# A change to a kernel

A Trainium2 kernel in raw Bass. Each change is traced through the code before it is run; then its result is given, and at the end why.

## The inputs

The reference program's inputs, by name, type and shape:

~~~text
x: float32 [16, 512, 128]
adj: float32 [512, 512]
L0_gnn_alpha_train: float32 [512]
L0_gnn_w: float32 [128, 128]
L0_gnn_d: float32 [128]
L0_gnn_fc_in_w: float32 [128, 128]
L0_gnn_fc_in_b: float32 [128]
L1_gnn_W1: float32 [128, 128]
L1_gnn_b1: float32 [128]
L1_gnn_W2: float32 [128, 128]
L1_gnn_b2: float32 [128]
~~~

## The kernel

This version passes the check below. Parts that the changes do not touch are left out, as marked.

~~~python
import math
import numpy as np
import concourse.bass as bass
from concourse import mybir
from contextlib import ExitStack
F32 = mybir.dt.float32
ALU = mybir.AluOpType
ACT = mybir.ActivationFunctionType
AX = mybir.AxisListType
P = 128
N = 512
T = N // P
# ... lines 13 to 30 left out
SPARK = 1e-16
# ... lines 32 to 35 left out
def shape_constants():
# ... lines 37 to 44 left out
    return {
# ... lines 46 to 48 left out
        "c_iota": np.broadcast_to(np.arange(N)[None], (P, N)),
# ... lines 50 to 55 left out
        "c_eye": np.broadcast_to(np.stack([np.eye(LEAF), np.eye(LEAF)[::-1]]).reshape(1, 2 * LEAF * LEAF), (P, 2 * LEAF * LEAF)),
    }
class Chain:
    def __init__(self, eng, sem):
        self.eng, self.sem, self.n = eng, sem, 0
# ... lines 61 to 63 left out
    def post(self, ins):
        ins.then_inc(self.sem, 1)
        self.n += 1
    def sync(self):
        self.eng.wait_ge(self.sem, self.n)
    def mark(self, ins):
        self.post(ins)
        return self.n
    def wait(self, number):
        self.eng.wait_ge(self.sem, number)
# ... lines 74 to 80 left out
def wide(ap, n):
    return ap.unsqueeze(2).broadcast_to([ap.shape[0], ap.shape[1], n])
def eig_gnn(nc, x, adj, alpha, w, d, fcw, fcb, W1, b1, W2, b2, consts, out, stop=99):
    ctx = ExitStack()
    with ctx:
        def sb(name, shape):
            return ctx.enter_context(nc.sbuf_tensor(name, shape, F32))
        def sem(name):
            return ctx.enter_context(nc.semaphore(name))
        ps = [ctx.enter_context(nc.psum_tensor(f"ps{i}", [P, N], F32)) for i in range(8)]
        ident = sb("ident", [P, P + 1])
# ... lines 92 to 98 left out
        lower = sb("lower", [P, P])
        before = sb("before", [P, T, N])
# ... lines 101 to 111 left out
        fcw_s = sb("fcw_s", [P, D])
        W1s = sb("W1s", [P, D])
        W2s = sb("W2s", [P, D])
        wT = sb("wT", [P, D])
# ... lines 116 to 122 stand in the diff
        UR = sb("UR", [P, 2 * T * N])
        U = UR[:, 0:T * N].rearrange("p (t n) -> p t n", t=T)
        m3 = UR[:, T * N:2 * T * N].rearrange("p (t n) -> p t n", t=T)
        pairs = UR[:, :].rearrange("p (t n s) -> p t n s", t=T, s=2)
        flat = UR[:, :].rearrange("p (t m) -> p t m", t=T)
# ... lines 128 to 133 left out
        small = sb("small", [P, 64])
# ... lines 135 to 170 left out
        inverse_roots_row_ready = sem("inverse_roots_row_ready")
        pairs_zeroed = sem("pairs_zeroed")
        x_ready = sem("x_ready")
        row_ready = sem("row_ready")
# ... lines 175 to 181 stand in the diff
        t_ready = sem("t_ready")
        beta_ready = sem("beta_ready")
        u1_ready = sem("u1_ready")
        u_ready = sem("u_ready")
        y_done = sem("y_done")
# ... lines 187 to 191 left out
        z_ready = sem("z_ready")
# ... lines 193 to 200 left out
        householder_chain = sem("householder_chain")
# ... lines 202 to 231 left out
        constants_ready = sem("constants_ready")
# ... lines 233 to 309 left out
        def window(b, j):
            wl = max(b, P)
            w0 = j * P // wl * wl
            return slice(w0, w0 + wl)
        def while_leaves_left(eng, more, ready, sweep, after=None):
# ... lines 315 to 317 left out
            with eng.Fori(0, CHUNKS):
                eng.reg_load(left, more[0:1, 0:1].bitcast(mybir.dt.int32))
                with eng.If_ne(left, 0):
                    with eng.Fori(0, SWEEPS):
                        sweep()
                    if after:
                        after()
                    take(eng, ready)
        NOTE = small[:, 23:24]
        S0, RN, Q, RQ, HK, RB, SG, GT, GZ, INVB, NINVB, U1, TMP, P0, BETAQ, RB0, HAL = (small[:, i:i + 1] for i in range(17))
# ... lines 328 to 334 stand in the diff
        def tiles_on(k):
            return slice((k + 1) // P, T)
        def window_of(k):
            tp = (k + 1) // P
            return tp, T - tp, (k + 1) % P
        def panels():
            for kb in range(PANEL, N - 1, PANEL):
                tp, n_on, pp = window_of(kb)
                if kb + 3 + n_on < N - 1:
                    yield kb, tp, n_on
        first_pair, current = [0] * N, [0] * N
        for i, (kb, tp, n_on) in enumerate(panels()):
            for k in range(kb + 3 + n_on, N):
                first_pair[k], current[k] = kb, (i + 1) % 2
        panel_at = {kb: (i, tp, n_on) for i, (kb, tp, n_on) in enumerate(panels())}
# ... lines 350 to 354 left out
        def column_of(k, tiles, s):
            return pairs[:, tiles, k, s]
# ... lines 357 to 360 left out
        powers = [ident[:, 0:P]] + [h[:, (i // 4), 3 * N + (i % 4) * P:3 * N + (i % 4 + 1) * P] for i in range(STEPS)]
# ... lines 362 to 374 left out
        def _(sp):
            sp.dma_start(m1[:, :, :], adj.rearrange("(j p) n -> p j n", p=P)).then_inc(adj_loaded, 16)
            sp.dma_start(ident[:, :], consts["c_ident"]).then_inc(tables_loaded, 16)
            sp.dma_start(lower[:, :], consts["c_lower"]).then_inc(tables_loaded, 16)
# ... lines 379 to 419 left out
        def _(pe):
# ... lines 421 to 440 left out
            def euler():
# ... lines 442 to 455 left out
                pe.wait_ge(constants_ready, 2)
                pe.wait_ge(euler_stored, n - 1)
                nc.tensor.transpose(ps[6 + n % 2][:, tile(0)], wmat[:, :], ident[:, 0:P])
                nc.tensor.transpose(ps[6 + n % 2][:, tile(1)], fcw_s[:, :], ident[:, 0:P]).then_inc(euler_ready, 1)
# ... lines 460 to 463 left out
                nc.tensor.matmul(ps[6 + n % 2][:, tile(0)], ident[:, 0:P], cI[:, :], start=False, stop=True).then_inc(euler_ready, 1)
# ... lines 465 to 505 left out
                for j in range(T):
                    last = nc.tensor.transpose(ps[6 + n % 2][0:STEPS + 1, tile(j)], ones_chain[:, j, :], ident[:, 0:P])
# ... lines 508 to 512 left out
                nc.tensor.transpose(ps[6 + n % 2][0:STEPS + 1, tile(0)], offset_cols, ident[:, 0:P]).then_inc(euler_ready, 1)
# ... lines 514 to 523 left out
                for grp in range(4):
                    cols = slice(grp * N, (grp + 1) * N)
                    for i in range(4):
                        b = grp * 4 + i
                        pe.wait_ge(euler_stored, n - 1)
                        for j in range(T):
                            last = nc.tensor.transpose(ps[6 + n % 2][:, tile(j)], xs[:, j, b * D:(b + 1) * D], ident[:, 0:P])
# ... lines 531 to 545 left out
                    for third in (2, 1, 0):
                        for m in range(T):
# ... lines 548 to 553 left out
                            if third == 0:
                                nc.tensor.matmul(ps[6 + n % 2][:, :].rearrange("p (b d) -> p b d", b=4), ident[:, 0:P],
                                                 offset_field[:, m:m + 1, :].broadcast_to([P, 4, D]), start=False, stop=False)
# ... lines 557 to 559 left out
                                                            start=(third == 2 and r == 0), stop=(r == STEP3 - 1 and (third == 2 or i == 3)))
                                if i < 3:
                                    yield
                            last.then_inc(euler_ready, 1)
                            n += 1
# ... lines 565 to 579 stand in the diff
                final = k == N - 2
                x_of = lambda j: pairs[:, j, k, 1:2]
                one = ident[:, pp:pp + 1]
                over = lambda col: col.broadcast_to([P, P])
                def pivot_row():
                    if npend:
                        pe.wait_ge(r_ready, k)
                        nc.tensor.matmul(ps[4][:, 0:2 * npend], over(one), flat[:, tp, 2 * first:2 * k],
                                         start=True, stop=True).then_inc(pivot_row_ready, 1)
                if n_on == 1:
                    reflected_product(k - 1)
                pe.wait_ge(x_ready, k + 1)
                if n_on > 1:
# ... lines 593 to 606 stand in the diff
                            pe.wait_ge(panel_added, adds_done)
                        nc.tensor.matmul(ps[3][:, 0:1], mats[current[k]][:, tp, tp * P:(tp + 1) * P], x_of(tp),
                                         start=True, stop=True).then_inc(y0_ready, 1)
                    pivot_row()
                for _ in range(euler_units(k)):
                    next(state, None)
                stage = panel_stage(k)
                if stage:
# ... lines 615 to 617 left out
                    if step < 2:
# ... lines 619 to 622 left out
                        else:
                            pe.wait_ge(r_ready, k)
                            for j in range(t0, T):
                                last = nc.tensor.transpose(ps[5][0:2 * PANEL, j * P:(j + 1) * P],
                                                           flat[:, j, 2 * (kb - PANEL):2 * kb], ident[:, 0:P])
# ... lines 628 to 637 left out
                if final:
# ... lines 639 to 643 left out
                else:
                    pe.wait_ge(y_done, k + 1)
                    nc.tensor.matmul(ps[3][:, 8:10], over(y[:, 0:1]), flat[:, tp, 2 * k + 1:2 * k + 3],
                                     start=True, stop=True).then_inc(cy_ready, 1)
            for _ in state:
                pass
            pe.wait_ge(diagonal_ready, 1)
            nc.tensor.matmul(ps[0][:, 0:1], ident[:, 0:1].broadcast_to([P, P]), small[:, 40:41], start=True, stop=True)
            for j in range(T):
                at = slice(max(j * P, 1), (j + 1) * P)
# ... lines 654 to 669 left out
            for li, b in enumerate(LEVELS):
                final = b == N
# ... lines 672 to 679 left out
                for w0, wl, js in windows(b):
                    win = slice(w0, w0 + wl)
                    for j in js:
                        nc.tensor.matmul(ps[0][:, win], split[:, 3, j:j + 1].broadcast_to([P, P]), perm16[:, j, win],
                                         start=(j == js[0]), stop=(j == js[-1]))
                    for half in range(2):
                        for part in range(NPART):
                            for j in js:
                                last = nc.tensor.matmul(
                                    ps[2 + half][:, win],
                                    split[:, part, half * T + j:half * T + j + 1].broadcast_to([P, P]),
# ... lines 691 to 701 left out
                for w0, wl, js in windows(b):
                    for i in js:
                        for r in js:
                            last = nc.tensor.transpose(ps[i][:, r * P:(r + 1) * P], m2[:, r, i * P:(i + 1) * P],
                                                       ident[:, 0:P])
                last.then_inc(basis_transposed, 1)
                pe.wait_ge(coefficients_ready, li + 1)
                for w0, wl, js in windows(b):
                    for i in js:
                        for j in js:
                            last = nc.tensor.transpose(ps[4 + i][:, j * P:(j + 1) * P], m1[:, j, i * P:(i + 1) * P],
                                                       ident[:, 0:P])
# ... lines 714 to 716 left out
                for w0, wl, js in windows(b):
                    win = slice(w0, w0 + wl)
                    for j in js:
                        for i in js:
                            lhs, rhs = (m3, A) if final else (A, m3)
# ... lines 722 to 732 left out
            for grp in range(T):
                for j in range(T):
                    last = nc.tensor.transpose(ps[grp][:, j * P:(j + 1) * P], U[:, j, grp * P:(grp + 1) * P],
                                               ident[:, 0:P])
            last.then_inc(u_transposed, 1)
            with pe.Fori(0, INV):
                take(pe, couplings_ready)
                for grp in range(T):
                    o = slice(grp * P, (grp + 1) * P)
# ... lines 742 to 745 left out
                for grp in range(T):
                    o = slice(grp * P, (grp + 1) * P)
# ... lines 748 to 767 left out
            for i in range(T):
                for j in range(T):
                    last = nc.tensor.transpose(ps[i][:, j * P:(j + 1) * P], Vt[:, j, i * P:(i + 1) * P], ident[:, 0:P])
# ... lines 771 to 795 left out
            for n in range(T * 4):
                m, grp = n // 4, n % 4
                if n >= 2:
                    pe.wait_ge(back_stored, n - 1)
                for j in range(T):
                    last = nc.tensor.matmul(ps[6 + n % 2][:, :], A[:, j, m * P:(m + 1) * P],
                                            h[:, j, grp * N:(grp + 1) * N], start=(j == 0), stop=(j == T - 1))
# ... lines 803 to 820 stand in the diff
                pool.wait_ge(gate_ready, 1)
                yield
                for j in range(T):
                    mine = slice(j * P, (j + 1) * P)
                    z.post(ts(Mrow[:, j, :], m1[:, j, :], c4[:, 14, j:j + 1], None, ALU.mult))
                    z(ts(offset_field[:, j, :], ident[:, 0:P], c4[:, 15, j:j + 1], None, ALU.mult))
# ... lines 827 to 830 left out
                for _ in range(32):
# ... lines 832 to 837 left out
                        z(tt(terms[j], terms[j], cI[:, :], ALU.add))
                        yield
                nc.gpsimd.tensor_copy(small[:, 41:42], ones[:, 0:1]).then_inc(terms_ready, 1)
                yield
# ... lines 842 to 854 stand in the diff
                if k >= 4:
                    next(setup, None)
                if k % PANEL == PANEL - 1:
                    z.restart()
            z.restart()
# ... lines 860 to 866 stand in the diff
            cos_r, nsin_r = rots[:, 1, :], rots[:, 2, :]
            over_rows = lambda v: v.unsqueeze(1).broadcast_to([NL, LEAF, LEAF])
            def products():
                z.post(tt(zcos[:, :, :], Zr[:, :, :], over_rows(cos_r), ALU.mult))
# ... lines 871 to 889 left out
        def _(act):
# ... lines 891 to 898 left out
            nc.scalar.activation(c4[:, 13, :], al4[:, :], ACT.Exp, scale=-1.0).then_inc(gate_exp_ready, 1)
            act.wait_ge(degrees_ready, 1)
            nc.scalar.activation(c4[:, 9, :], c4[:, 8, :], ACT.Sqrt).then_inc(degree_roots_ready, 1)
            def euler():
                n = 0
                tile = lambda m: slice(m * P, (m + 1) * P)
                for m in range(T):
                    yield
                    act.wait_ge(euler_ready, n + 1)
                    nc.scalar.activation(Mt[:, m, :], ps[6 + n % 2][:, :], ACT.Copy).then_inc(euler_stored, 1)
# ... lines 909 to 911 left out
                nc.scalar.activation(wT[:, :], ps[6 + n % 2][:, tile(0)], ACT.Copy)
                nc.scalar.activation(fcwT[:, :], ps[6 + n % 2][:, tile(1)], ACT.Copy)
                nc.scalar.activation(wTd[:, :], ps[6 + n % 2][:, tile(0)], ACT.Copy, scale=dcol[:, 0:1]).then_inc(euler_stored, 1)
                n += 1
                yield
                for i in range(1, STEPS + 1):
                    act.wait_ge(euler_ready, n + 1)
                    nc.scalar.activation(powers[i], ps[6 + n % 2][:, tile(0)], ACT.Copy, scale=DT if i == 1 else 1.0).then_inc(euler_stored, 1)
                    n += 1
                    yield
                for half in range(2):
                    act.wait_ge(euler_ready, n + 1)
                    for i in range(4):
                        j = STEPS - (half * 4 + i + 1)
                        last = nc.scalar.activation(terms[j], ps[6 + n % 2][:, tile(i)], ACT.Copy, scale=float(BINOMIAL[STEPS][j]))
# ... lines 927 to 930 left out
                nc.scalar.activation(offset_cols, ps[6 + n % 2][:, 0:STEPS + 1], ACT.Copy).then_inc(euler_stored, 1)
                n += 1
                yield
                for after_it in (M2t, M3t):
                    for m in range(T):
# ... lines 936 to 938 left out
                        nc.scalar.activation(after_it[:, m, :], ps[6 + n % 2][:, :], ACT.Copy).then_inc(euler_stored, 1)
                        n += 1
                        yield
                for at, width in ((1, 1), (2, 1), (3, 3), (6, 3)):
# ... lines 943 to 945 left out
                    nc.scalar.activation(ones_chain[:, :, at:at + width], ps[6 + n % 2][:, 0:T * width].rearrange("p (t v) -> p t v", t=T),
                                         ACT.Copy).then_inc(euler_stored, 1)
# ... lines 948 to 950 left out
                nc.scalar.activation(ones_rows, ps[6 + n % 2][0:STEPS + 1, :], ACT.Copy).then_inc(euler_stored, 1)
# ... lines 952 to 954 left out
                nc.scalar.activation(offset_rows, ps[6 + n % 2][0:STEPS + 1, tile(0)], ACT.Copy).then_inc(euler_stored, 1)
# ... lines 956 to 958 left out
                nc.scalar.activation(offset_field, ps[6 + n % 2][:, :].rearrange("p (t n) -> p t n", t=T), ACT.Copy).then_inc(euler_stored, 1)
                n += 1
                yield
                for grp in range(4):
                    cols = slice(grp * N, (grp + 1) * N)
                    for i in range(4):
                        for r in range(STEP3):
                            for _ in range(T - 1 if r else 1):
                                yield
                            act.wait_ge(euler_ready, n + 1)
                            nc.scalar.activation(Zt[r][i], ps[6 + n % 2][:, :], ACT.Copy).then_inc(euler_stored, 1)
                            n += 1
                            yield
                    for third in (2, 1, 0):
                        for m in range(T):
                            for _ in range(3 if third == 2 else 7):
                                yield
                            act.wait_ge(euler_ready, n + 1)
                            nc.scalar.activation(middle[:, m, :] if third == 1 else h[:, m, cols], ps[6 + n % 2][:, :],
                                                 ACT.Copy).then_inc(euler_stored, 1)
                            n += 1
# ... lines 980 to 988 stand in the diff
                final = k == N - 2
                below = lower[:, pp:pp + 1]
                if n_on > 1:
# ... lines 992 to 1000 stand in the diff
                    nc.scalar.activation(NA, ps[2][:, 2 * npend - 2:2 * npend + 3], ACT.Copy).then_inc(root_ready, 1)
# ... lines 1002 to 1031 stand in the diff
                for _ in range(euler_units(k)):
                    next(state, None)
                stage = panel_stage(k)
                if stage:
                    kb, step, index, t0, n0 = stage
                    if step < 2 + n0:
                        panel_inputs += 1
                    if step < 2:
                        act.wait_ge(panel_ready, panel_inputs)
                        nc.scalar.activation(panel_rows[step][:, kb if step else t0 * P:N], ps[5][0:2 * PANEL, kb if step else t0 * P:N],
                                             ACT.Copy).then_inc(panel_copied, 1)
            for _ in state:
# ... lines 1044 to 1061 left out
            for li, b in enumerate(LEVELS):
# ... lines 1063 to 1065 left out
                for i in range(T):
                    win = window(b, i)
                    last = nc.scalar.activation(m3[:, i, win], ps[i][:, win], ACT.Copy)
# ... lines 1069 to 1072 left out
                for i in range(T):
                    win = window(b, i)
                    last = nc.scalar.activation(A[:, i, win], ps[4 + i][:, win], ACT.Copy)
                last.then_inc(coefficients_t_stored, 1)
                act.wait_ge(new_vectors_ready, li + 1)
                for j in range(T):
                    win = window(b, j)
                    last = nc.scalar.activation(Vt[:, j, win], ps[j][:, win], ACT.Copy)
# ... lines 1081 to 1084 left out
            for grp in range(T):
                last = nc.scalar.activation(m2[:, grp, :], ps[grp][:, :], ACT.Copy)
            last.then_inc(u_transposed_stored, 1)
            for n in range(T):
                act.wait_ge(uv_ready, n + 1)
                nc.scalar.activation(WX1, ps[0][:, :], ACT.Copy).then_inc(uv_stored, 1)
                act.wait_ge(wuv_ready, n + 1)
                nc.scalar.activation(WX2, ps[1][:, :], ACT.Copy).then_inc(wuv_stored, 1)
            act.wait_ge(vectors_transposed, 1)
            for i in range(T):
                last = nc.scalar.activation(A[:, i, :], ps[i][:, :], ACT.Copy)
            last.then_inc(vectors_t_stored, 1)
            for n in range(B):
# ... lines 1098 to 1100 left out
                nc.scalar.activation(hid[n % 2], ps[2 + n % 2][:, :], ACT.Relu, bias=b1col[:, 0:1]).then_inc(hidden_stored, 1)
            layernorm_scalar(T)
        @block.vector
        def _(dve):
# ... lines 1105 to 1112 left out
            for j in range(T):
                c.post(stt(out=junk[:, j * P:(j + 1) * P], in0=m1[:, j, j * P:(j + 1) * P], scalar=1.0,
                           in1=ident[:, 0:P], op0=ALU.mult, op1=ALU.mult, accum_out=dg[:, j:j + 1]))
# ... lines 1116 to 1119 left out
            c(ts(pos, deg, 0.0, None, ALU.is_gt))
            ts(dmx, deg, TINY, None, ALU.max).then_inc(degrees_ready, 1)
            dve.wait_ge(degree_roots_ready, 1)
            c(nc.vector.reciprocal(dis, dsq))
# ... lines 1124 to 1133 left out
            for m in range(T):
                dve.wait_ge(adj_transposed, m + 1)
                c.post(tt(A[:, m, :], ps[1 + m][:, :], m1[:, m, :], ALU.add))
            c.sync()
            dve.wait_ge(inverse_roots_row_ready, 1)
            for j in range(T):
                c.post(stt(out=A[:, j, :], in0=A[:, j, :], scalar=half[:, j:j + 1],
                           in1=ps[0][:, :], op0=ALU.mult, op1=ALU.mult))
            c.sync()
            for j in range(T):
                c.post(stt(out=A[:, j, j * P:(j + 1) * P], in0=ident[:, 0:P],
                           scalar=dd[:, j:j + 1], in1=A[:, j, j * P:(j + 1) * P],
                           op0=ALU.mult, op1=ALU.add))
            c.sync()
            h_ = Chain(dve, householder_chain)
            dve.wait_ge(pairs_zeroed, 1)
# ... lines 1150 to 1156 stand in the diff
                if n_on == 1:
                    return h_.mark(stt(out=space[:, 0:2 * npend].rearrange("p (l s) -> p l s", s=2),
                                       in0=pairs[:, T - 1, first:first + npend, :], scalar=1.0, in1=swapped,
                                       op0=ALU.mult, op1=ALU.mult, accum_out=out[:, 0:1]))
                mine = space[:, 0:n_on * 2 * npend]
                h_(tt(mine.rearrange("p (t l s) -> p t l s", t=n_on, s=2), pairs[:, tiles, first:first + npend, :],
                      swapped.unsqueeze(1).broadcast_to([P, n_on, npend, 2]), ALU.mult))
                return h_.mark(nc.vector.tensor_reduce(out[:, 0:n_on], mine.rearrange("p (t l) -> p t l", t=n_on), AX.X, ALU.add))
            def next_reflected(k):
                tp, n_on, pp = window_of(k)
                on, here = slice(tp, T), slice(0, n_on)
                first, npend = first_pair[k], k - first_pair[k]
                mat = mats[current[k]]
                a1 = AH[:, on, k]
                if npend:
                    dve.wait_ge(pivot_row_ready, k)
                    h_.wait(corrections(acorr, on, n_on, first, npend, ps[4], am[:, 192:384]))
                    h_(tt(a1, mat[:, on, k + 1], acorr[:, here], ALU.add))
                else:
                    h_(nc.vector.tensor_copy(a1, mat[:, on, k + 1]))
                if k == N - 2:
                    return
# ... lines 1179 to 1186 stand in the diff
            narrow_from = next(k for k in range(N) if window_of(k)[1] == 1)
            state = {"panel": 0, "added": 0}
            def householder(k):
                tp, n_on, pp = window_of(k)
                on, here = slice(tp, T), slice(0, n_on)
                first, npend = first_pair[k], k - first_pair[k]
                mat = mats[current[k]]
                wide_now = n_on > 1
                final = k == N - 2
                x_now, u_now = column_of(k, on, 1), column_of(k, on, 0)
# ... lines 1197 to 1203 stand in the diff
                stage = panel_stage(k)
                if stage:
                    kb, step, index, t0, n0 = stage
                    if step < 2 + n0:
# ... lines 1208 to 1215 left out
                if wide_now:
                    w = slice(k + 1, N)
                    dve.wait_ge(row_ready, k + 1)
                    for i in range(n_on):
                        h_.post(stt(out=scratch[i][:, w], in0=mat[:, tp + i, w], scalar=1.0, in1=ps[0][:, w],
                                    op0=ALU.mult, op1=ALU.mult, accum_out=y0[:, i:i + 1]))
                if k:
                    dve.wait_ge(s_ready, k)
                    has_hk = h_.mark(ts(HK, ps[1][:, 0:1], RQ, -0.5, ALU.mult, ALU.mult))
                dve.wait_ge(root_ready, 2 * k + 1)
                inverse = h_.mark(nc.vector.reciprocal(RB0, S0))
                dve.wait_ge(root_ready, 2 * k + 2)
                if k:
                    tb, nb, _ = window_of(k - 1)
                    h_.wait(has_hk)
                    has_fix = h_.mark(stt(out=ps[2][:, 2 * npend - 1:2 * npend], in0=NA[:, 0:1], scalar=HK, in1=NA[:, 1:2],
                                          op0=ALU.mult, op1=ALU.add))
                    if nb == 1:
                        dve.wait_ge(u_ready, k)
                    stt(out=column_of(k - 1, slice(tb, T), 1), in0=column_of(k - 1, slice(tb, T), 0), scalar=HK,
                        in1=column_of(k - 1, slice(tb, T), 1), op0=ALU.mult, op1=ALU.add).then_inc(r_ready, 1)
                h_.wait(inverse)
                has_rn = h_.mark(stt(out=RN, in0=N2, scalar=RB0, in1=S0, op0=ALU.mult, op1=ALU.add))
                if npend and not final:
# ... lines 1240 to 1249 stand in the diff
                    source = y0[:, here] if wide_now else ps[3][:, here]
                    if npend:
                        h_.wait(has_corr)
                        tt(y[:, here], source, corr[:, here], ALU.add).then_inc(y_done, 1)
# ... lines 1254 to 1281 stand in the diff
                dve.wait_ge(cy_ready, k + 1)
# ... lines 1283 to 1289 stand in the diff
                off = on_next.start - tp
                stt(out=column_of(k + 1, on_next, 1), in0=ucN[:, off:n_on], scalar=TMP, in1=tcol[:, off:n_on],
                    op0=ALU.mult, op1=ALU.add).then_inc(x_ready, 1)
            for k in range(N - 1):
                if k == 2:
# ... lines 1295 to 1297 left out
                    c(nc.vector.reciprocal(a4, a4))
# ... lines 1299 to 1304 left out
            for j in range(T):
                first = max(j * P, 1)
                at, diagonal = slice(first - 1, (j + 1) * P - 1), junk[:, first:(j + 1) * P]
                h_(stt(out=diagonal, in0=pairs[:, j, at, 0], scalar=2.0, in1=pairs[:, j, at, 1], op0=ALU.mult, op1=ALU.mult))
                h_(tt(diagonal, diagonal, AH[:, j, at], ALU.add))
                h_.post(tt(diagonal, diagonal, ident[:, first - j * P:P], ALU.mult))
# ... lines 1311 to 1319 left out
            def layernorm(j, done, a, b, centred, result):
# ... lines 1321 to 1332 left out
                ln(nc.vector.reciprocal(lnv[:, 3, :], sd))
# ... lines 1334 to 1409 left out
            DL, _, EL, DL1, DIF, E4, _, SG1, SG2, DEN, TWO, NTWO, MR = (S1(i) for i in range(12, 25))
# ... lines 1411 to 1489 left out
            def pivots():
                for n, i in enumerate(range(LEAF - 2, -1, -1)):
                    inverse = q.mark(nc.vector.reciprocal(at(TV, i + 1), at(QV if n else AV, i + 1)))
                    two_by_two(2 * n)
                    q.wait(inverse)
# ... lines 1495 to 1497 left out
                    q.wait(pivot)
# ... lines 1499 to 1636 left out
            for li, b in enumerate(LEVELS):
# ... lines 1638 to 1831 left out
                def secular(at, slope, meanwhile=lambda: None):
# ... lines 1833 to 1839 left out
                    if slope:
                        g.wait(has_sum1)
# ... lines 1842 to 1875 left out
                for n in range(NEWTON):
# ... lines 1877 to 1879 left out
                    g.wait(has_f)
# ... lines 1881 to 1883 left out
                    g.wait(has_slope)
# ... lines 1885 to 1887 left out
                    g.wait(has_slope)
                    has_inverse = g.mark(nc.vector.reciprocal(Hp, Hp))
                    g.wait(has_side)
                    g.post(nc.vector.copy_predicated(lo, neg.bitcast(U32), t4))
                    has_bounds = g.mark(nc.vector.copy_predicated(hi, npos.bitcast(U32), t4))
                    g.wait(has_inverse)
                    has_move = g.mark(tt(x1, H, Hp, ALU.mult))
                    g.wait(has_bounds)
                    has_gap = g.mark(tt(q16, hi, lo, ALU.subtract))
                    g.wait(has_move)
                    g.post(tt(x1, t4, x1, ALU.subtract))
                    g.wait(has_gap)
# ... lines 1900 to 1963 left out
            for n in range(B + 1):
# ... lines 1965 to 1969 left out
                if n >= 1:
                    dve.wait_ge(mlp_ready, n)
                    tt(h[:, :, (n - 1) * D:n * D], ps[4 + (n + 1) % 2][:, :].rearrange("p (m d) -> p m d", m=T),
                       b2_r[:, :].unsqueeze(1).broadcast_to([P, T, D]), ALU.add).then_inc(mlp_stored, 1)
# ... lines 1974 to 2000 left out
~~~

## The check

Each version is built for the chip and then run in the instruction-level simulator with its race detector on. The run must end, and the outputs must be finite and agree with the reference within bounds. A version can fail by a data race, a semaphore race, a deadlock, NaN or inf, wrong values, a read of memory that it has not written, or a refusal by the build. The simulator fills memory that was never written with NaN and refuses most reads of bytes that still belong to an earlier tile. The race detector takes semaphore waits and drains, with what follows from them, as order. Queue order serves between TensorE's matmuls and transposes, except in the row-tile case below; on another engine it does not order a compute instruction's write after an earlier compute instruction's read, whatever the distance. It also counts as data races, when nothing orders them, two engines on one PSUM bank and 32-partition quadrant, reads included; two matmuls from different row tiles of one tiling mode into one bank and quadrant; and two Pool instructions in which different Q7 cores both read or both write the same 16 partitions, the cores being counted from each operand's start partition. A wait on an engine's compute instruction covers its earlier compute instructions. Most reads of SBUF or PSUM bytes last written under another tensor's name are refused, padding included.

## Change 1, to the kernel above

~~~diff
--- before.py
+++ after.py
@@ -116,7 +116,7 @@
         wTd = sb("wTd", [P, D])
         fcwT = sb("fcwT", [P, D])
         cI = sb("cI", [P, P])
-        sparks = sb("sparks", [P, P])
+        sparks = sb("sparks", [P, P, 2])
         swap = sb("swap", [2 * PANEL, 2 * PANEL])
         A = sb("A", [P, T, N])
         AsT = sb("AsT", [P, T, N])
@@ -175,7 +175,10 @@
         root_ready = sem("root_ready")
         xm_ready = sem("xm_ready")
         r_ready = sem("r_ready")
-        e_ready = sem("e_ready")
+        rq_ready = sem("rq_ready")
+        yq_ready = sem("yq_ready")
+        zq_ready = sem("zq_ready")
+        unit_cleared = sem("unit_cleared")
         signs_ready = sem("signs_ready")
         invb_ready = sem("invb_ready")
         mb_ready = sem("mb_ready")
@@ -328,7 +331,7 @@
         NA, CY = small[:, 44:49], small[:, 50:52]
         XN, N2, AL = (NA[:, i:i + 1] for i in (2, 3, 4))
         corr, y, z, ucN, tcol, y0, acorr, yq = (c4[:, i, :] for i in range(8))
-        MB, SPART = small[:, 32:33], small[:, 33:34]
+        MB, SPART, MBS = small[:, 32:33], small[:, 33:34], small[:, 34:36]
         scratch = [junk[:, :], eye[:, :, :].rearrange("p a b -> p (a b)"), leafsel[:, :], iota[:, :]]
         panel_rows = [junk_a[0:2 * PANEL, :], qrow[0:2 * PANEL, :]]
         mats = [A, Vt]
@@ -565,15 +568,17 @@
                             yield
             def reflected_product(k):
                 tp, n_on, pp = window_of(k)
-                pe.wait_ge(z_ready, k + 1)
                 if n_on >= 2:
+                    pe.wait_ge(z_ready, k + 1)
                     nc.tensor.matmul(ps[1][:, 0:1], ones[:, :], SPART, start=True, stop=True).then_inc(s_ready, 1)
                 else:
+                    pe.wait_ge(zq_ready, k + 1)
                     pe.wait_ge(u_ready, k + 1)
                     nc.tensor.matmul(ps[1][:, 0:1], pairs[:, tp, k, 1:2].broadcast_to([P, P]), pairs[:, tp, k, 0:1],
                                      start=True, stop=True).then_inc(s_ready, 1)
             state = euler()
             adds_done = 0
+            narrow_from = next(k for k in range(N) if window_of(k)[1] == 1)
             for k in range(N - 1):
                 tp, n_on, pp = window_of(k)
                 first, npend = first_pair[k], k - first_pair[k]
@@ -593,14 +598,17 @@
                     for j in range(tp, T):
                         last = nc.tensor.transpose(ps[0][:, j * P:(j + 1) * P], over(x_of(j)), ident[:, 0:P])
                     last.then_inc(row_ready, 1)
-                    if k:
-                        reflected_product(k - 1)
-                pe.wait_ge(xm_ready, k + 1)
-                pe.wait_ge(e_ready, k + 1)
+                if k <= narrow_from:
+                    pe.wait_ge(xm_ready, k + 1)
+                if k:
+                    pe.wait_ge(u_ready, k)
+                    pe.wait_ge(zq_ready, k)
                 for j in range(tp, T):
                     last = nc.tensor.matmul(ps[2][:, 0:2 * npend + 3], over(x_of(j)), flat[:, j, 2 * first:2 * k + 3],
                                             start=(j == tp), stop=(j == T - 1))
                 last.then_inc(dots_ready, 1)
+                if n_on > 1 and k:
+                    reflected_product(k - 1)
                 if n_on == 1:
                     if not final:
                         if current[k] != current[k - 1]:
@@ -803,18 +811,23 @@
                 last.then_inc(back_ready, 1)
         @block.gpsimd
         def _(pool):
-            nc.gpsimd.memset(UR[:, :], 0.0).then_inc(pairs_zeroed, 1)
             z = Chain(pool, pool_chain)
+            z.post(nc.gpsimd.memset(UR[:, :], 0.0))
+            z.post(nc.gpsimd.memset(sparks[:, :, :], 0.0))
             ts, tt = nc.gpsimd.tensor_scalar, nc.gpsimd.tensor_tensor
             stt = nc.gpsimd.scalar_tensor_tensor
             nc.gpsimd.memset(ones_chain[:, :, 0:1], 1.0)
             for j in range(STEPS + 1):
                 nc.gpsimd.memset(binomials[:, j:j + 1], float(BINOMIAL[STEPS][j]))
             pool.wait_ge(tables_loaded, 16 * 2)
+            z.sync()
+            for t in range(T):
+                units = nc.gpsimd.tensor_copy(pairs[:, t, t * P:(t + 1) * P, 0], ident[:, 0:P])
+            units.then_inc(pairs_zeroed, 1)
             ts(cI[:, :], ident[:, 0:P], (1.0 - DT) / DT, None, ALU.mult)
             nc.gpsimd.tensor_copy(swap[:, :].rearrange("p (l s) -> p l s", s=2),
                                   ident[0:2 * PANEL, 0:2 * PANEL].rearrange("p (l s) -> p l s", s=2)[:, :, ::-1])
-            ts(sparks[:, :], ident[:, 0:P], SPARK, None, ALU.mult).then_inc(constants_ready, 1)
+            ts(sparks[:, :, 1], ident[:, 0:P], SPARK, None, ALU.mult).then_inc(constants_ready, 1)
             def preparations():
                 pool.wait_ge(weights_loaded, 16 * 8)
                 ts(dcol[:, :], dcol[:, :], 0.0, 1.0, ALU.max, ALU.min).then_inc(constants_ready, 1)
@@ -842,13 +855,13 @@
             setup = preparations()
             for k in range(N - 1):
                 pool.wait_ge(root_ready, 2 * k + 2)
-                z.post(ts(SG, AL, 0.0, 0.5, ALU.is_ge, ALU.subtract))
-                z.post(ts(GZ, XN, 0.0, 0.5, ALU.is_le, ALU.subtract))
-                ts(GT, XN, 0.0, None, ALU.is_gt)
-                z.sync()
-                tt(HAL, AL, SG, ALU.mult)
+                z(ts(SG, AL, 0.0, 0.5, ALU.is_ge, ALU.subtract))
+                tt(HAL, AL, SG, ALU.mult).then_inc(signs_ready, 1)
+                z(ts(GZ, XN, 0.0, 0.5, ALU.is_le, ALU.subtract))
                 tt(P0, GZ, SG, ALU.mult).then_inc(signs_ready, 1)
+                ts(GT, XN, 0.0, None, ALU.is_gt).then_inc(signs_ready, 1)
                 if window_of(k)[1] > 1:
+                    pool.wait_ge(signs_ready, 3 * k + 3)
                     pool.wait_ge(beta_ready, k + 1)
                     z(tt(U1, AL, erow[:, k:k + 1], ALU.subtract))
                     tt(U1, U1, GT, ALU.mult).then_inc(u1_ready, 1)
@@ -860,7 +873,7 @@
             if stop <= 2:
                 return
             pool.wait_ge(tridiagonal_ready, 1)
-            pool.wait_ge(e_ready, N)
+            pool.wait_ge(unit_cleared, 1)
             z(nc.gpsimd.tensor_copy(Vt[:, :, :], pairs[:, :, :, 0]))
             z.restart()
             nc.gpsimd.tensor_copy(U, Vt[:, :, :]).then_inc(vectors_packed, 1)
@@ -980,9 +993,7 @@
                             yield
             state = euler()
             panel_inputs = 0
-            act.wait_ge(pairs_zeroed, 1)
             act.wait_ge(tables_loaded, 16 * 2)
-            nc.scalar.activation(flat[:, 0, 2:3], ident[:, 1:2], ACT.Copy).then_inc(e_ready, 1)
             for k in range(N - 1):
                 tp, n_on, pp = window_of(k)
                 first, npend = first_pair[k], k - first_pair[k]
@@ -992,9 +1003,6 @@
                     act.wait_ge(x_ready, k + 1)
                     nc.scalar.activation(column_of(k, slice(tp + 1, T), 0), column_of(k, slice(tp + 1, T), 1), ACT.Copy)
                     nc.scalar.activation(pairs[:, tp, k, 0:1], pairs[:, tp, k, 1:2], ACT.Copy, scale=below).then_inc(xm_ready, 1)
-                if not final:
-                    nt, _, npp = window_of(k + 1)
-                    nc.scalar.activation(flat[:, nt, 2 * k + 4:2 * k + 5], ident[:, npp:npp + 1], ACT.Copy).then_inc(e_ready, 1)
                 act.wait_ge(dots_ready, k + 1)
                 nc.scalar.activation(S0, ps[2][:, 2 * npend + 1:2 * npend + 2], ACT.Sqrt).then_inc(root_ready, 1)
                 if npend:
@@ -1002,30 +1010,27 @@
                 else:
                     nc.scalar.activation(NA[:, 2:5], ps[2][:, 0:3], ACT.Copy).then_inc(root_ready, 1)
                 if final:
-                    nc.scalar.activation(pairs[:, tp, N - 1, 0:1], ident[:, 0:1], ACT.Copy, scale=0.0).then_inc(e_ready, 1)
+                    nc.scalar.activation(pairs[:, tp, N - 1, 0:1], ident[:, 0:1], ACT.Copy, scale=0.0).then_inc(unit_cleared, 1)
                 if k and window_of(k - 1)[0] != tp:
                     nc.scalar.activation(pairs[:, tp - 1, k, 0:1], ident[:, 0:1], ACT.Copy, scale=0.0)
                 if not final:
                     after = (k + 2) % P
-                    act.wait_ge(invb_ready, k + 1)
                     if n_on > 1:
-                        act.wait_ge(xm_ready, k + 1)
-                        nc.scalar.activation(ucN[:, 0:n_on], column_of(k, slice(tp, T), 0), ACT.Copy, scale=RQ)
-                    nc.scalar.activation(MB, below, ACT.Copy, scale=INVB).then_inc(mb_ready, 1)
-                    act.wait_ge(mb_ready, k + 1)
-                    act.wait_ge(y_done, k + 1)
-                    if n_on > 1:
-                        nc.scalar.activation(yq[:, 0:n_on], y[:, 0:n_on], ACT.Copy, scale=RQ)
-                    if after:
-                        if n_on > 1:
+                        act.wait_ge(invb_ready, k + 1)
+                        nc.scalar.activation(MB, below, ACT.Copy, scale=INVB).then_inc(mb_ready, 1)
+                        act.wait_ge(y_done, k + 1)
+                        if after:
                             nc.scalar.activation(tcol[:, 1:n_on], y[:, 1:n_on], ACT.Copy, scale=INVB)
-                        nc.scalar.activation(tcol[:, 0:1], y[:, 0:1], ACT.Identity, scale=MB,
-                                             bias=sparks[:, after:after + 1]).then_inc(t_ready, 1)
-                    else:
-                        if n_on > 2:
-                            nc.scalar.activation(tcol[:, 2:n_on], y[:, 2:n_on], ACT.Copy, scale=INVB)
-                        nc.scalar.activation(tcol[:, 1:2], y[:, 1:2], ACT.Identity, scale=INVB,
-                                             bias=sparks[:, 0:1]).then_inc(t_ready, 1)
+                            act.wait_ge(mb_ready, k + 1)
+                            nc.scalar.activation(tcol[:, 0:1], y[:, 0:1], ACT.Identity, scale=MB,
+                                                 bias=sparks[:, after, 1:2]).then_inc(t_ready, 1)
+                        else:
+                            if n_on > 2:
+                                nc.scalar.activation(tcol[:, 2:n_on], y[:, 2:n_on], ACT.Copy, scale=INVB)
+                            nc.scalar.activation(tcol[:, 1:2], y[:, 1:2], ACT.Identity, scale=INVB,
+                                                 bias=sparks[:, 0, 1:2]).then_inc(t_ready, 1)
+                        act.wait_ge(rq_ready, k + 1)
+                        nc.scalar.activation(yq[:, 0:n_on], y[:, 0:n_on], ACT.Copy, scale=RQ).then_inc(yq_ready, 1)
                     act.wait_ge(u1_ready, k + 1)
                     nc.scalar.activation(pairs[:, tp, k, 0:1], ident[:, pp:pp + 1], ACT.Identity, scale=U1,
                                          bias=pairs[:, tp, k, 0:1]).then_inc(u_ready, 1)
@@ -1150,7 +1155,7 @@
             dve.wait_ge(constants_ready, 1)
             h_.post(nc.vector.tensor_copy(small[:, 40:41], A[:, 0, 0:1]))
             h_.post(nc.vector.tensor_copy(column_of(0, slice(1, T), 1), A[:, 1:T, 0]))
-            stt(out=pairs[:, 0, 0, 1:2], in0=A[:, 0, 0:1], scalar=lower[:, 0:1], in1=sparks[:, 1:2],
+            stt(out=pairs[:, 0, 0, 1:2], in0=A[:, 0, 0:1], scalar=lower[:, 0:1], in1=sparks[:, 1, 1:2],
                 op0=ALU.mult, op1=ALU.add).then_inc(x_ready, 1)
             def corrections(out, tiles, n_on, first, npend, bank, space):
                 swapped = bank[:, 0:2 * npend].rearrange("p (l s) -> p l s", s=2)[:, :, ::-1]
@@ -1179,8 +1184,10 @@
                 if n_on == 1:
                     h_.post(stt(out=z[:, here], in0=a1, scalar=erow[:, k:k + 1], in1=y[:, here], op0=ALU.mult, op1=ALU.subtract))
                 else:
-                    dve.wait_ge(t_ready, k + 1)
-                    h_(stt(out=column_of(k, on, 1), in0=a1, scalar=BETAQ, in1=yq[:, here], op0=ALU.mult, op1=ALU.subtract))
+                    dve.wait_ge(yq_ready, k + 1)
+                    stt(out=column_of(k, on, 1), in0=a1, scalar=BETAQ, in1=yq[:, here],
+                        op0=ALU.mult, op1=ALU.subtract).then_inc(zq_ready, 1)
+                    dve.wait_ge(zq_ready, k + 1)
                     dve.wait_ge(u_ready, k + 1)
                     stt(out=am[:, 508:508 + n_on], in0=column_of(k, on, 1), scalar=1.0, in1=column_of(k, on, 0),
                         op0=ALU.mult, op1=ALU.mult, accum_out=SPART).then_inc(z_ready, 1)
@@ -1197,7 +1204,7 @@
                 beta = erow[:, k:k + 1]
                 below = lower[:, pp:pp + 1]
                 dve.wait_ge(x_ready, k + 1)
-                if not wide_now:
+                if k == narrow_from:
                     tt(u_now, x_now, below, ALU.mult).then_inc(xm_ready, 1)
                 if k and window_of(k - 1)[1] > 1:
                     next_reflected(k - 1)
@@ -1240,10 +1247,14 @@
                     dve.wait_ge(r_ready, k)
                     h_.wait(has_fix)
                     has_corr = corrections(corr, on, n_on, first, npend, ps[2], am[:, 0:192])
-                dve.wait_ge(signs_ready, k + 1)
                 h_.wait(has_rn)
+                has_rb = h_.mark(nc.vector.reciprocal(RB, RN))
+                dve.wait_ge(signs_ready, 3 * k + 1)
                 has_q = h_.mark(stt(out=Q, in0=RN, scalar=HAL, in1=N2, op0=ALU.mult, op1=ALU.add))
-                has_rb = h_.mark(nc.vector.reciprocal(RB, RN))
+                if wide_now:
+                    dve.wait_ge(signs_ready, 3 * k + 2)
+                    h_.wait(has_rb)
+                    stt(out=INVB, in0=P0, scalar=8.0, in1=RB, op0=ALU.mult, op1=ALU.mult).then_inc(invb_ready, 1)
                 if not final:
                     if not wide_now:
                         dve.wait_ge(y0_ready, k + 1 - narrow_from)
@@ -1254,28 +1265,41 @@
                     else:
                         h_.sync()
                         nc.vector.tensor_copy(y[:, here], source).then_inc(y_done, 1)
-                h_.wait(has_q)
-                has_rq = h_.mark(nc.vector.reciprocal(RQ, Q))
                 if wide_now:
                     dve.wait_ge(y_done, k + 1)
                     h_.post(tt(CY[:, 1:2], y[:, 0:1], ident[:, pp:pp + 1], ALU.mult))
                     stt(out=am[:, 504:504 + n_on], in0=y[:, here], scalar=1.0, in1=x_now,
                         op0=ALU.mult, op1=ALU.mult, accum_out=CY[:, 0:1]).then_inc(y_ready, 1)
-                h_.wait(has_rb)
-                stt(out=INVB, in0=P0, scalar=8.0, in1=RB, op0=ALU.mult, op1=ALU.mult).then_inc(invb_ready, 1)
-                h_.post(stt(out=NINVB, in0=P0, scalar=-8.0, in1=RB, op0=ALU.mult, op1=ALU.mult))
-                if wide_now:
+                    h_.wait(has_q)
+                    nc.vector.reciprocal(RQ, Q).then_inc(rq_ready, 1)
+                    h_.post(stt(out=NINVB, in0=P0, scalar=-8.0, in1=RB, op0=ALU.mult, op1=ALU.mult))
+                    dve.wait_ge(xm_ready, k + 1)
+                    dve.wait_ge(rq_ready, k + 1)
+                    h_.post(ts(ucN[:, here], u_now, RQ, None, ALU.mult))
                     ts(beta, RN, P0, 2.0, ALU.mult, ALU.mult).then_inc(beta_ready, 1)
                     dve.wait_ge(beta_ready, k + 1)
-                    h_.wait(has_rq)
                     h_.post(tt(BETAQ, beta, RQ, ALU.mult))
                 else:
-                    h_(ts(beta, RN, P0, 2.0, ALU.mult, ALU.mult))
+                    h_.wait(has_q)
+                    has_rq = h_.mark(nc.vector.reciprocal(RQ, Q))
+                    dve.wait_ge(signs_ready, 3 * k + 2)
+                    h_.wait(has_rb)
+                    has_invb = h_.mark(stt(out=NINVB, in0=P0, scalar=-8.0, in1=RB, op0=ALU.mult, op1=ALU.mult))
+                    has_beta = h_.mark(ts(beta, RN, P0, 2.0, ALU.mult, ALU.mult))
                     if not final:
-                        dve.wait_ge(xm_ready, k + 1)
-                        h_.post(ts(ucN[:, here], u_now, RQ, None, ALU.mult))
+                        masks = lower[:, pp:pp + 2][:, ::-1]
+                        h_.wait(has_rq)
+                        h_.post(stt(out=ucN[:, 0:2], in0=x_now[:, 0:1].broadcast_to([P, 2]), scalar=RQ, in1=masks,
+                                    op0=ALU.mult, op1=ALU.mult))
+                        h_.wait(has_invb)
+                        has_mb = h_.mark(ts(MBS, masks, NINVB, None, ALU.mult))
+                        h_.wait(has_beta)
+                        dve.wait_ge(signs_ready, 3 * k + 3)
                         stt(out=U1, in0=AL, scalar=beta, in1=GT, op0=ALU.subtract, op1=ALU.mult).then_inc(u1_ready, 1)
-                    dve.wait_ge(y_done, k + 1) if not final else None
+                        dve.wait_ge(y_done, k + 1)
+                        h_.wait(has_mb)
+                        h_.post(stt(out=tcol[:, 0:2], in0=MBS, scalar=y[:, 0:1], in1=sparks[:, (k + 2) % P, :],
+                                    op0=ALU.mult, op1=ALU.subtract))
                     next_reflected(k)
                 if final:
                     return
@@ -1283,7 +1307,11 @@
                 h_.sync()
                 has_tmp = h_.mark(stt(out=TMP, in0=NINVB, scalar=ps[3][:, 8:9], in1=ps[3][:, 9:10], op0=ALU.mult, op1=ALU.add))
                 if not wide_now:
-                    ts(x_now, z[:, here], RQ, None, ALU.mult).then_inc(z_ready, 1)
+                    ts(x_now, z[:, here], RQ, None, ALU.mult).then_inc(zq_ready, 1)
+                    h_.wait(has_tmp)
+                    stt(out=pairs[:, tp, k + 1, :], in0=ucN[:, 0:2], scalar=TMP, in1=tcol[:, 0:2],
+                        op0=ALU.mult, op1=ALU.subtract).then_inc(x_ready, 1)
+                    return
                 dve.wait_ge(t_ready, k + 1)
                 h_.wait(has_tmp)
                 on_next = tiles_on(k + 1)
~~~

### Trace

1. Hunks in diff order.
 - `sparks` becomes `[P, P, 2]`, 512 more bytes per partition.
 - `e_ready` goes; `rq_ready`, `yq_ready`, `zq_ready`, `unit_cleared` come.
 - `MBS = small[:, 34:36]` is new.
 - PE: narrow `reflected_product` waits `zq_ready`; the wide one moves behind the dots; dots wait on `u_ready`, `zq_ready`, and on `xm_ready` only for `k <= narrow_from`.
 - Pool setup: unit columns are written into `pairs[..., 0]`; two memsets go on the chain.
 - Pool loop: three `signs_ready` increments per k.
 - Pool tail: `unit_cleared` replaces `e_ready`.
 - ACT: unit writes and the `pairs_zeroed` wait go; narrow `ucN`, `tcol`, `MB`, `yq` work goes; wide `ucN` goes.
 - DVE: takes over `ucN` and narrow `tcol`, and writes both slots of column k+1 at once when narrow.

2. Unit columns. The old writes put e at `flat[:, nt, 2k+4]`, which is slot 0 of column k+2, tile (k+2)//128. The new copies give column m, tile m//128, e_(m%128): the same set plus column 0. Does column 0 leave a stray e_0? At k=0 tp=0, and ACT overwrites `pairs[:, tp, k, 0:1]` after `x_ready`. Columns 127, 255 and 383 have tp one tile further on; the kept line `pairs[:, tp - 1, k, 0:1] ... scale=0.0` clears them. Column 511 is cleared by the line with `unit_cleared`. No unit survives into U.

3. Setup order. The memset of `UR` and the unit copies overlap; `z.sync()` at 2 separates them. `ident` is covered by `tables_loaded`. `pairs_zeroed` sits on the last copy and covers the earlier ones. ACT lost its `pairs_zeroed` wait: its first touch of pairs is behind `x_ready >= 1`, which DVE raises after `wait_ge(pairs_zeroed, 1)`. `sparks[:, :, 0]` is zeroed before that same sync, and `constants_ready` follows the write of slot 1. All these Pool operands start at partition 0.

4. Pool signs. `z(SG)` syncs, HAL reads it, count 3k+1; `z(GZ)` syncs, P0, count 3k+2; GT, 3k+3. The last value is 3·511 = 1533. DVE waits 3k+1 for Q and 3k+2 before INVB, NINVB and beta. GT is read by Pool after its own 3k+3 wait when wide, by DVE after 3k+3 when narrow. Can ACT overwrite XN at k+1 while GT still reads it? ACT's `u1_ready` wait at k comes from an instruction placed after the 3k+3 wait, so GT is finished.

5. Dots at k wide. They read column k-1 with slot 0 = u and slot 1 = q. `u_ready >= k` and `zq_ready >= k` cover both. `zq_ready` counts one per k: wide k raises it inside `next_reflected(k)` at step k+1, narrow k at its own end. At step 383 the call for 382 makes 383, then the narrow write makes 384; one engine, in sequence. Step 510 wants 510, supplied by k=509.

6. Does moving `reflected_product` create a cycle? PE at k runs dots, then waits `z_ready >= k`. DVE raises that in `next_reflected(k-1)`, which needs `pivot_row_ready` k-1, `yq_ready` k and `u_ready` k, all step k-1 work. The `yq` copy needs `rq_ready` from DVE before its `cy_ready` wait. `invb_ready` needs only signs and RB. HK then waits `s_ready`, which PE gives after dots without needing HK. No loop is seen. The r update of column k-1 also waits `root_ready` 2k+2, hence after dots read that column.

7. Is PSUM bank 1 safe with the later write? DVE's HK read at k-1 precedes `z_ready` k (or `zq_ready`) on DVE, and PE waits on it. Bank 2 use follows dots, then root, then DVE as printed.

8. Wide `ucN` on DVE reads `u_now`; ACT later rewrites that slot with `scale=U1`. DVE issues `ucN`, then beta with `beta_ready`; Pool waits that, gives `u1_ready`, ACT waits. A wait on the beta instruction covers the earlier read. `xm_ready` and `rq_ready` precede the read. `ucN` is next overwritten after DVE waits `x_ready`.

9. y and RQ reuse. ACT's `yq` reads both at k; DVE waits `yq_ready` at the start of k+1 before it writes either. Narrow `RQ` is read by the x_now scaling with `zq_ready`; PE waits that before the next dots and `s_ready`, which DVE awaits before rewriting RQ. INVB's ACT readers finish under `t_ready`.

10. Narrow arithmetic, k=383, pp=0: masks are `[lower[1], lower[0]]`. Column 384 needs slot 1 over rows beyond the pivot of 383, `lower[pp]`, and slot 0 masked again by its own below, `lower[pp+1]`; the reversal gives that. tcol = -INVB·mask·y - spark, and the final subtract turns both positive, as before. Spark sits in slot 1 only, where the old masked slot lacked it. At k=509, pp=126, the slice ends at 128, the spark index is 127: in bounds. The final step takes no masks.

11. Narrow order. `ucN` waits `has_rq`; MBS `has_invb`; U1 `has_beta`; tcol `has_mb` and `y_done`; `h_.sync()` covers ucN, tcol and z before the last writes. `cy_ready` shows PE has read unit k+1 and x_now. MBS is rewritten next step after that sync. ACT's u write reads slot 0 after `u1_ready`, which follows `x_ready`. At k=383 slot 0 comes from the retained `xm_ready` multiply, so PE's 384 is met; `xm_ready` stops there.

12. The early `return` skips only `t_ready` and the wide store, whose ACT side is now also wide-only. `mb_ready`, `invb_ready` and `yq_ready` have wide producers and wide waiters. Any other uses of `small` columns 34 and 35 would be in left-out lines.

13. Operands: `[P, 2]` shapes throughout, all SBUF starting at partition 0, ordinary scalar pointers; the reversed slice is an element step within a row. The Trainium skill asks that two SBUF inputs start in one quadrant, and they do.

14. No fault was found. The riskiest access is DVE's write of both slots of column k+1 over the preset unit; `dve.wait_ge(cy_ready, k + 1)` closes it, since cy follows dots on PE. Residual risk lies in left-out lines, such as semaphore bounds and `small` use. The forecast is that the version should pass.

Verdict before the run: it passes the check (chance of passing: 80 in 100).

### Result

The version passed the check. It also gave the right result on a Trainium2 chip.

## Why change 1 passed

A near version failed with a data race:

~~~text
RaceCondition: Single-core race (core 0)
WRITE(UR) without proper synchronization with prior op READ(UR) which is DVE instruction #49, but this WRITE is only synchronized with DVE instructions through #48.
Prior Instruction I-23961 : DVE TensorScalarPtr wait:S[rq_ready]>=1 out=[dt.float32@c4_set+12:[[64, 128], [1, 4]]] in=[dt.float32@UR_set:[[4096, 128], [1024, 4]], dt.float32@small_set+3:[[64, 128], [1, 1]]] op0=AluOpType.mult reverse0=False op1=AluOpType.bypass reverse1=False apply_transpose=False is_tensor_scalar_addr=False is_scalar_tensor_tensor=False is_tensor_tensor_scan=False negate_second_output=False  update:S[householder_chain]++1
[cut]
~~~

From that version to this one:

~~~diff
--- before.py
+++ after.py
@@ -1274,12 +1274,13 @@
                     nc.vector.reciprocal(RQ, Q).then_inc(rq_ready, 1)
                     h_.post(stt(out=NINVB, in0=P0, scalar=-8.0, in1=RB, op0=ALU.mult, op1=ALU.mult))
-                    ts(beta, RN, P0, 2.0, ALU.mult, ALU.mult).then_inc(beta_ready, 1)
                     dve.wait_ge(xm_ready, k + 1)
                     dve.wait_ge(rq_ready, k + 1)
                     h_.post(ts(ucN[:, here], u_now, RQ, None, ALU.mult))
+                    ts(beta, RN, P0, 2.0, ALU.mult, ALU.mult).then_inc(beta_ready, 1)
                     dve.wait_ge(beta_ready, k + 1)
                     h_.post(tt(BETAQ, beta, RQ, ALU.mult))
                 else:
-                    has_rq = None if final else h_.mark(nc.vector.reciprocal(RQ, Q))
+                    h_.wait(has_q)
+                    has_rq = h_.mark(nc.vector.reciprocal(RQ, Q))
                     dve.wait_ge(signs_ready, 3 * k + 2)
                     h_.wait(has_rb)
~~~

In a wide step DVE now computes `h_.post(ts(ucN[:, here], u_now, RQ, None, ALU.mult))`, reading slot 0 of column k in `UR`. ACT later rewrites that slot's `tp` tile with `scale=U1`. ACT waits for `u1_ready`, which Pool raises only after `pool.wait_ge(beta_ready, k + 1)`. So ACT is ordered after DVE only through the instruction that raises `beta_ready`, and earlier ones. The rule is the check's: a wait on an engine's compute instruction covers its earlier compute instructions.

Here `ts(beta, RN, P0, 2.0, ALU.mult, ALU.mult).then_inc(beta_ready, 1)` comes right after the `ucN` read, so the chain covers the read.

The near version issued beta before it. Its message names the reader: DVE instruction #49, I-23961, `rq_ready` >= 1, input `UR_set` with four tiles, scalar at `small_set+3` (`RQ`), output at `c4_set+12` (`ucN`), so k=0. The write to `UR` was ordered only through #48, likely beta. The writer is cut off; it is likely ACT's U1 write.

The removed ACT version did this copy itself, before its `mb_ready` increment, and its own `act.wait_ge(mb_ready, k + 1)` covered that read ahead of the `scale=U1` write, so no DVE read of that slot needed covering. Narrow steps read `x_now`, slot 1, for `ucN`.

The trace in hindsight. Step 8 decided it: it set the `ucN` read against ACT's rewrite and closed it by `ucN` being issued before beta. Step 14 named a different riskiest access, the write of column k+1.

Step 1, "narrow `ucN`, `tcol`, `MB`, `yq` work goes", is false: the removed ACT `ucN` and `yq` copies stood under `if n_on > 1`, and narrow `ucN` was already on DVE. Step 13, "`[P, 2]` shapes throughout", is false: the wide `ucN` and `yq` operands are `[P, n_on]`.

Recounted and right: 1533, 383 then 384, 510, and 127 at k=509. The pass settles, for the check, the doubts over a cycle in step 6 and over possible left-out uses of `small` columns 34 and 35 in step 12, which that step left open.

To carry over. To carry the order, when a read moves to another engine and a later writer is ordered only through one semaphore of that engine, check that the increment sits on the moved read itself or on a compute instruction issued after it, or comes behind a wait or an explicit drain of that engine that covers the read.
